# A change to a kernel

A Trainium2 kernel in raw Bass for eight cores. Each change is traced through the code before it is run; then its result is given, and at the end why.

## The inputs

From the reference program:

~~~python
kernel_name = 'mk_seq_postln_d1_jaxref_1024_f1c22a'
~~~

The reference program's inputs, by name, type and shape, before any split over the cores:

~~~text
L0_attn_src: float32 [2, 8192, 1024]
L0_attn_ln1_g: float32 [1024]
L0_attn_ln1_b: float32 [1024]
L0_attn_ln2_g: float32 [1024]
L0_attn_ln2_b: float32 [1024]
L0_attn_W1: float32 [1024, 4096]
L0_attn_b1: float32 [4096]
L0_attn_W2: float32 [4096, 1024]
L0_attn_b2: float32 [1024]
L0_ffn_Wg: float32 [8, 1024]
L0_ffn_bg: float32 [8]
L0_ffn_w1: float32 [8, 2048, 1024]
L0_ffn_w2: float32 [8, 1024, 1024]
~~~

## The kernel

This version passes the check below. Parts that the changes do not touch are left out, as marked.

~~~python
import numpy as np
import ml_dtypes
import concourse.bass as bass
import concourse.mybir as mybir
from concourse.bass_utils import run_bass_kernel_spmd
F32 = mybir.dt.float32
BF16 = mybir.dt.bfloat16
I32 = mybir.dt.int32
U32 = mybir.dt.uint32
AF = mybir.ActivationFunctionType
ALU = mybir.AluOpType
AX = mybir.AxisListType
NCORES = 8
T = 2048
HALO = 256
TH = T + 2 * HALO
D = 1024
DC = 8
H = 16
S = 8192
DFF = 4096
NHC = DFF // 128
NT = T // 128
NKT = TH // 128
NB = NT // 2
E = 8
MDFF = 2048
LN_EPS = 1e-5
CAP = 640
CT = CAP // 128
CH = CAP // 2
NSLOT = E * CAP
ROW = 1088
BIG = 4096.0
W_CT = 512
# ... lines 36 to 41 stand in the diff
    def __init__(self, nc, name):
        self.h = nc.alloc_semaphore(name)
        self.n = 0
    def inc(self, instr, k=1):
        instr.then_inc(self.h, k)
        self.n += k
        return (self.h, self.n)
    def now(self):
        return (self.h, self.n)
class Bump:
    def __init__(self, lo, hi):
        self.at, self.hi = lo, hi
    def take(self, nbytes):
        o = (self.at + 31) // 32 * 32
        self.at = o + nbytes
        assert self.at <= self.hi, (self.at, self.hi)
        return o
class Builder:
# ... lines 60 to 62 left out
        self.te, self.ve, self.se, self.sy, self.ge = nc.tensor, nc.vector, nc.scalar, nc.sync, nc.gpsimd
# ... lines 64 to 73 left out
    def wait(self, eng, *toks):
        for tok in toks:
            if tok is None:
                continue
            h, n = tok
            key = (eng.engine, id(h))
            if self.seen.get(key, 0) >= n:
                continue
            self.seen[key] = n
            eng.wait_ge(h, n)
    def dram(self):
        nc = self.nc
        def ext(name, shape, dt=F32):
            return nc.dram_tensor(name, shape, dt, kind="ExternalInput").ap()
        self.d_srcTB = ext("srcTB", [NKT, 128, DC, 128])
        self.d_srcP = ext("srcP", [TH, D])
        self.d_w1 = ext("w1", [D, DFF])
        self.d_w2 = ext("w2", [DFF, D])
        self.d_b1T = ext("b1T", [128, NHC])
        self.d_rows = ext("rows", [5, D])
        self.d_bg = ext("bg", [1, E])
        self.d_wgT = ext("wgT", [D, E])
        self.d_mw1 = ext("mw1", [E, D, MDFF])
        self.d_mw2 = ext("mw2", [E, D, D])
        self.d_ident = ext("identm", [128, 128], BF16)
        self.d_tri = ext("tri", [128, 2, 128], BF16)
        self.d_sut = ext("sut", [128, 128], BF16)
        self.d_vones = ext("vones", [128, NKT], BF16)
        self.d_misc = ext("misc", [128, 48])
# ... lines 103 to 108 stand in the diff
        def at(name, shape, dt, off):
            return nc.alloc_sbuf_tensor_at(name, shape, dt, offset=off).ap()
        cb = Bump(SBUF_BASE, SBUF_BASE + 4352)
# ... lines 112 to 114 left out
        self.IDENT = con("ident_s", [128, 128], BF16)
        self.TRI = con("tri_s", [128, 2, 128], BF16)
        self.SUT = con("sut_s", [128, 128], BF16)
        self.ONESB = con("onesb_s", [128, 128], BF16)
        self.WG = con("wg_s", [128, DC, E], F32)
        self.WGC = con("wgc_s", [128, DC, 2 * E], BF16)
        self.BG = con("bg_s", [128, E], F32)
        self.B1T = con("b1t_s", [128, NHC], F32)
        self.MISC = con("misc_s", [128, 48], F32)
        self.VONES = con("vones_s", [128, NKT], BF16)
# ... lines 125 to 132 left out
        self.BASEC = con("basec_s", [128, E], F32)
# ... lines 134 to 158 left out
        W2O = W1O + 65536
        RO = W2O + 65536
        self.W1 = at("w1_s", [128, DC, DFF], BF16, W1O)
        self.W2 = at("w2_s", [128, NHC, D], BF16, W2O)
        nb = Bump(RO, SBUF_END)
        u01 = nb.take(2 * 4096)
        g1o = nb.take(4096)
# ... lines 166 to 181 stand in the diff
                  at("u2", [128, D], F32, u23), at("u3", [128, D], F32, u23 + 4096)]
# ... lines 183 to 194 stand in the diff
        self.W2E = [at(f"w2e{k}", [128, DC, D], BF16, W2O + 16384 * k) for k in range(2)]
        w = Bump(W2O + 32768, W2O + 65536)
        self.XT = [at(f"xt{k}", [128, DC, CAP], BF16, w.take(DC * CAP * 2)) for k in range(2)]
# ... lines 198 to 212 left out
        self.PS = nc.alloc_psum_tensor("ps", [128, 8, 512], F32).ap()
        self.PSB = self.PS.bitcast(BF16)
    def sems(self):
# ... lines 216 to 224 stand in the diff
        self.cG1 = Ctr(nc, "c_g1")
        self.cG2 = Ctr(nc, "c_g2")
        self.cU = [Ctr(nc, f"c_u{k}") for k in range(4)]
        self.cAC = [Ctr(nc, f"c_ac{k}") for k in range(4)]
        self.cSB = [Ctr(nc, f"c_sb{k}") for k in range(2)]
        self.cXI = Ctr(nc, "c_xi")
# ... lines 231 to 236 stand in the diff
        self.cOS = [Ctr(nc, f"c_os{k}") for k in range(3)]
    def preload_set(self, name):
        from concourse.hw_specs import get_activation_tables
        names = list(get_activation_tables(self.nc.m.arch).keys())
        self.se.add_instruction(mybir.InstLoadActFuncSet(
            name=self.nc.get_next_instruction_name(), act_func_set_id=names.index(name),
            ins=[], outs=[]))
    def stats(self, k, src):
        ve, sV = self.ve, self.sV
        ve.bn_stats(self.ST[k][:, 0:6], src[:, 0:512])
        self.wait(ve, sV.inc(ve.bn_stats(self.ST[k][:, 6:12], src[:, 512:1024])))
        self.wait(ve, sV.inc(ve.bn_aggr(self.MV[k], self.ST[k])))
        return sV.inc(ve.tensor_scalar_add(self.VE[k], self.MV[k][:, 1:2], LN_EPS))
# ... lines 250 to 318 stand in the diff
        t = self.sT.inc(te.matmul(self.PS[:, 0, :], self.SRCB[0:64, 2, 0, :], self.SRCB[0:64, 0:4, 0, :],
# ... lines 320 to 330 left out
        self.v_negm = self.sV.inc(ve.tensor_scalar(self.NEGM, self.PS[:, 1, 0:1], -1.0, 24.0, ALU.mult, ALU.add))
    def attention(self):
        te, ve, se, sy, ge = self.te, self.ve, self.se, self.sy, self.ge
        sT, sV, sS = self.sT, self.sV, self.sS
        PS, ES = self.PS, self.ES
# ... lines 336 to 341 stand in the diff
            i, hp = divmod(n, 8)
            b0 = 3 * (n % 2)
            if hp == 0:
                self.wait(te, *(self.k_tok[i + j] for j in range(5)))
# ... lines 346 to 359 left out
        def ex(n):
            b0 = 3 * (n % 2)
            self.wait(se, t_qk[n])
            if n >= 4:
                self.wait(se, t_pv[n - 4])
            src = bass.AP(PS.tensor, PS.offset + 512 * b0, [[4096, 128], [896, 2], [1, 640]])
# ... lines 366 to 374 left out
        def pv(n):
            i, hp = divmod(n, 8)
            g = group(n)
            bank = 6 + g % 2
            if hp == 0:
                self.wait(te, *(self.vt_tok[i + j] for j in range(5)))
            if hp % 3 == 0 and g >= 2:
                self.wait(te, v_ev[g - 2])
            self.wait(te, v_mk[n])
            mm = None
            for hf in range(2):
                c0 = 65 * (2 * (hp % 3) + hf)
                for j in range(5):
                    mm = te.matmul(PS[:, bank, c0:c0 + 65],
                                   ES[:, n % 4, 640 * hf + 128 * j:640 * hf + 128 * j + 128],
# ... lines 390 to 395 stand in the diff
                return
            g = group(n)
            bank, k = 6 + g % 2, g % 2
            h0 = 6 * (hp // 3)
            nh = 6 if hp != 7 else 4
            p = PS[:, bank, 0:65 * nh].rearrange("p (h c) -> p h c", c=65)
            self.wait(ve, t_pv[n])
            self.wait(ve, sV.inc(ve.reciprocal(self.RD[k][:, 0:nh], p[:, :, 64])))
# ... lines 404 to 419 stand in the diff
                ex(n)
            if 0 <= n - 1 < NU:
# ... lines 422 to 424 left out
            if 0 <= n - 4 < NU:
# ... lines 426 to 436 stand in the diff
    def load_u(self, t, *free):
        sy = self.sy
        self.wait(sy, self.ys_tok[t], *free)
        self.u_tok[t] = self.cU[t % 4].inc(sy.dma_start(out=self.U[t % 4], in_=self.d_y[128 * t:128 * t + 128, :]), 16)
    def load_sb(self, t, *free):
        sy, ge = self.sy, self.ge
        self.wait(sy, *free)
        self.sbl_tok[t] = self.cSB[t % 2].inc(
            sy.dma_start(out=self.SB[t % 2], in_=self.d_srcP[HALO + 128 * t:HALO + 128 * t + 128, :]), 16)
    def add_sb(self, t):
        ge = self.ge
        self.wait(ge, self.sbl_tok[t], self.g2_tok)
        self.p_sb[t] = self.sP.inc(ge.tensor_add(self.SB[t % 2], self.SB[t % 2], self.B2L))
    def prep_stats(self, t):
        self.wait(self.ve, self.u_tok[t])
        k = t % 2
        self.p_r1[t] = self.rstd(k, self.stats(k, self.U[t % 4]))
    def prep_affine(self, t):
        ve, se, ge, sV = self.ve, self.se, self.ge, self.sV
        k, u = t % 2, self.U[t % 4]
        self.wait(ve, self.g1_tok)
# ... lines 458 to 469 stand in the diff
        mm = None
# ... lines 471 to 474 left out
    def prep_ut(self, t, *free):
        se = self.se
        self.t_ut[t] = self.transpose8(self.UBF, self.s_ub[t])
        self.wait(se, self.t_ut[t], *free)
        c = 128 * (t % 2)
        self.x_bank3 = self.s_ut[t] = self.sS.inc(
            se.copy(self.UT[:, :, c:c + 128], self.PSB[:, 3, :].rearrange("p (c n) -> p c n", c=DC)))
    def post(self, t):
# ... lines 483 to 489 stand in the diff
        self.wait(ve, sV.inc(ve.scalar_tensor_tensor(u, u, self.MV[k][:, 0:1], self.G2, ALU.subtract, ALU.mult)))
        self.wait(ve, p, self.p_sb[t])
        self.v_sb[t] = sV.inc(ve.scalar_tensor_tensor(u, u, self.RS[k], self.SB[t % 2], ALU.mult, ALU.add))
        self.wait(ve, self.v_sb[t])
        p = self.rstd(k, self.stats(k, u))
        self.wait(ve, p)
# ... lines 496 to 516 stand in the diff
            se.copy(self.HT, self.PSB[:, 3, :].rearrange("p (c n) -> p c n", c=DC)))
    def gate_lo(self, t):
        te, se = self.te, self.se
        self.wait(te, self.s_ht[t], self.v_cum.get(t - 1))
        mm = None
        for dc in range(DC):
            mm = te.matmul(self.PS[:, 2, 0:16], self.HT[:, dc, :], self.WGC[:, dc, :], start=(dc == 0), stop=False)
        t_h = self.sT.inc(mm)
        self.t_lo[t] = tok = self.transpose8(self.LO, self.v_lo[t])
        self.wait(se, tok, t_h)
        self.x_bank3 = self.s_lt[t] = self.sS.inc(
            se.copy(self.HT, self.PSB[:, 3, :].rearrange("p (c n) -> p c n", c=DC)))
    def gate_mm(self, t):
        te, ve, se, sV = self.te, self.ve, self.se, self.sV
        g, PS = self.G, self.PS
        self.wait(te, self.s_lt[t])
        mm = None
        for dc in range(DC):
            mm = te.matmul(PS[:, 2, 0:8], self.HT[:, dc, :], self.WGC[:, dc, 0:8], start=False, stop=(dc == DC - 1))
        self.t_glo[t] = self.sT.inc(mm)
        w = lambda ins: self.wait(ve, sV.inc(ins))
        iota = self.MISC[:, 0:16].rearrange("p (a e) -> p a e", a=2)
        self.wait(ve, self.t_glo[t])
# ... lines 540 to 545 left out
        s_ex = self.sS.inc(se.activation(g["ex"], g["df"], AF.Exp))
        w(ve.max_index(g["ix"], g["srt"], g["lg"]))
# ... lines 548 to 563 stand in the diff
        self.wait(ve, s_ex)
        w(ve.tensor_scalar_add(g["df"], g["ex"], 1.0))
        w(ve.reciprocal(g["w"][:, 0:1], g["df"]))
        w(ve.tensor_mul(g["w"][:, 1:2], g["ex"], g["w"][:, 0:1]))
# ... lines 568 to 580 stand in the diff
                out=self.d_xg, out_offset=bass.IndirectOffsetOnAxis(ap=self.SI[t % 2][:, a:a + 1], axis=0),
                in_=hii, in_offset=None, bounds_check=self.r_slot, oob_is_err=False), 16)
# ... lines 583 to 627 stand in the diff
                bank = n % 2
# ... lines 629 to 634 left out
                t1 = sT.inc(mm)
# ... lines 636 to 697 stand in the diff
        v_fl = sV.inc(ve.tensor_scalar(self.FLAG, g["df"], float(CAP), None, ALU.is_gt))
        for eng in (te, ve, se, sy, ge):
            self.wait(eng, v_fl)
        over = nc.values_load(self.FLAG[0:1, 0:1], min_val=0, max_val=1, skip_runtime_bounds_check_because="written as 0 or 1 by is_gt")
        with nc.If(over > 0):
            saved = dict(self.seen)
            self.dense()
# ... lines 705 to 728 stand in the diff
                out=self.XGI[e % 2],
# ... lines 730 to 738 left out
        na = nb = 0
        def transposes(e, t):
# ... lines 741 to 743 left out
            bank = 4 + 2 * r
# ... lines 745 to 747 left out
            if t == 0 and e >= 2:
                self.wait(te, t_w1[e - 2])
            mm = None
            for dc in range(DC):
# ... lines 752 to 760 stand in the diff
        for t in range(CT):
            transposes(0, t)
        s_sg, v_a = {}, {}
# ... lines 764 to 771 stand in the diff
                self.wait(ge, p0, xg_tok[e])
                if e >= 1:
                    self.wait(ge, *(gs_tok[CT * (e - 1) + x] for x in range(CT)))
                if gi >= 8:
                    self.wait(ge, gs_tok[gi - 8], v_o[gi - 8])
                ga_tok[gi] = self.cGA[sl].inc(ge.indirect_dma_start(
# ... lines 778 to 783 stand in the diff
                ra, rb = na % 2, nb % 2
                na += 1
# ... lines 786 to 807 left out
                if j == 0 and e >= 1:
                    self.wait(ve, t_w2[e - 1, CT - 1])
                v_a[n] = sV.inc(ve.tensor_mul(self.AB[:, j, :].rearrange("p (x n) -> p x n", x=2),
                                              self.SG[n % 2].rearrange("p (x n) -> p x n", x=2),
# ... lines 812 to 817 stand in the diff
                sl = gi % 8
                ra = na % 2
# ... lines 820 to 832 left out
                self.wait(ve, t_w2[e, t], ga_tok[gi])
# ... lines 834 to 844 left out
                def finish(gi=gi, sl=sl, q=q, p_r=p_r, k=k, t=t, e=e):
                    o = gi % 3
                    self.wait(ve, p_r, os_tok.get(gi - 3))
# ... lines 848 to 850 left out
                    os_tok[gi] = self.cOS[o].inc(ge.indirect_dma_start(
# ... lines 852 to 862 stand in the diff
            self.wait(ge, c.now())
        for c in self.cGS:
            self.wait(ge, c.now())
    def dense(self):
        nc = self.nc
        te, ve, se, sy, ge = self.te, self.ve, self.se, self.sy, self.ge
        fT, fV, fS, fP = (Ctr(nc, "f_" + x) for x in "tvsp")
        fD, fO = Ctr(nc, "f_d"), Ctr(nc, "f_o")
        PS, PSB = self.PS, self.PSB
        end_b = (self.t_f1end, self.t_f2end, self.v_cum[NT - 1], self.s_lt[NT - 1],
                 *(self.sc_tok[t] for t in (NT - 2, NT - 1)),
# ... lines 874 to 879 stand in the diff
            rows = self.d_acc[512 * c:512 * c + 512, :].rearrange("(t p) n -> p t n", p=128)
            self.wait(ge, t_end, v_end, o_tok)
            fD.inc(ge.dma_start(out=self.FX, in_=rows), 16)
            self.wait(ge, fD.now())
            d_x = fD.inc(ge.dma_start(out=self.FY, in_=rows), 16)
            self.wait(te, d_x)
            for t in range(4):
                if t:
                    self.wait(te, fS.now())
# ... lines 889 to 895 left out
            self.wait(te, fS.now())
            for e in range(E):
                self.wait(ge, t_end, v_end, d_x)
                fD.inc(ge.dma_start(out=W1E, in_=self.d_mw1[e].rearrange("(c p) n -> p c n", p=128)), 16)
                self.wait(ge, fD.now())
                d_w = fD.inc(ge.dma_start(out=W2E, in_=self.d_mw2[e].rearrange("(c p) n -> p c n", p=128)), 16)
                self.wait(te, d_w, v_end)
                for j in range(DC):
                    if j:
                        self.wait(te, fV.now())
# ... lines 906 to 912 left out
                    if j:
                        self.wait(se, fV.now())
# ... lines 915 to 917 left out
                self.wait(te, fV.now())
                for t in range(4):
                    if t:
                        self.wait(te, fV.now())
# ... lines 922 to 933 left out
            for t in range(4):
# ... lines 935 to 942 left out
                self.wait(sy, v_end)
                o_tok = fO.inc(sy.dma_start(out=self.d_out[512 * c + 128 * t:512 * c + 128 * t + 128, :], in_=self.FO), 16)
        self.wait(sy, o_tok)
# ... lines 946 to 950 left out
def make_inputs(core, X):
    bf = ml_dtypes.bfloat16
    b, t0 = core // 4, 2048 * (core % 4)
    src = np.asarray(X["L0_attn_src"][b], np.float32)
    pad = np.zeros((TH, D), np.float32)
    lo, hi = max(0, t0 - HALO), min(S, t0 + T + HALO)
# ... lines 957 to 960 left out
    k = np.arange(128)[:, None]
    q = np.arange(128)[None, :]
# ... lines 963 to 968 stand in the diff
# ... lines 969 to 995 left out
~~~

## The check

Each version is built for the chip and then run in the instruction-level simulator with its race detector on. The run must end, and the outputs must be finite and agree with the reference within bounds. A version can fail by a data race, a semaphore race, a deadlock, NaN or inf, wrong values, a read of memory that it has not written, or a refusal by the build. The simulator fills memory that was never written with NaN and refuses most reads of bytes that still belong to an earlier tile. The race detector takes semaphore waits and drains, with what follows from them, as order. Queue order serves between TensorE's matmuls and transposes, except in the row-tile case below; on another engine it does not order a compute instruction's write after an earlier compute instruction's read, whatever the distance. It also counts as data races, when nothing orders them, two engines on one PSUM bank and 32-partition quadrant, reads included; two matmuls from different row tiles of one tiling mode into one bank and quadrant; and two Pool instructions in which different Q7 cores both read or both write the same 16 partitions, the cores being counted from each operand's start partition. A wait on an engine's compute instruction covers its earlier compute instructions. Most reads of SBUF or PSUM bytes last written under another tensor's name are refused, padding included.

## Change 1, to the kernel above

~~~diff
--- before.py
+++ after.py
@@ -36,6 +36,7 @@
 W_F = 520
 W_S = 528
 W_T = 536
+PRE = (0, 1, 2, 4, 6)
 SBUF_BASE = 16512
 SBUF_END = 229376 - 64
 class Ctr:
@@ -103,6 +104,8 @@
         self.d_out = nc.dram_tensor("out", [T, D], F32, kind="ExternalOutput").ap()
         self.d_y = nc.dram_tensor("y_d", [T, D], F32, kind="Internal").ap()
         self.d_acc = nc.dram_tensor("acc_d", [T, D], F32, kind="Internal").ap()
+        self.d_pw1 = nc.dram_tensor("pw1_d", [len(PRE), 128, DC, MDFF], BF16, kind="Internal").ap()
+        self.d_pw2 = nc.dram_tensor("pw2_d", [len(PRE), 128, DC, D], BF16, kind="Internal").ap()
         self.d_xg = nc.dram_tensor("xg_d", [NSLOT, ROW // 2], I32, kind="Internal").ap()
     def sbuf(self):
         nc = self.nc
@@ -166,16 +169,17 @@
         b1o = nb.take(4096)
         self.G1 = at("g1_s", [128, D], F32, g1o)
         self.B1 = at("b1_s", [128, D], F32, b1o)
+        self.UBF = at("ubf", [128, D], BF16, nb.take(2048))
         RA = nb.at
         a = Bump(RA, SBUF_END)
         self.SRCB = at("srcb", [128, 7, DC, 128], BF16, a.take(7 * 2048))
         self.VTOK = at("vtok", [128, 7, H, 65], BF16, a.take(7 * 2080))
-        self.VST = at("vst", [128, 2, D], BF16, a.take(2 * 2048))
-        self.ES = at("es", [128, 4, 1280], BF16, a.take(4 * 2560))
-        self.Y = at("ya", [128, 3, D], F32, a.take(3 * 4096))
-        self.TMP = at("tmpa", [128, 2, 384], F32, a.take(2 * 1536))
-        self.ONESF = at("onesf_s", [1, 128], F32, W2O)
-        self.IDENTF = at("identf_s", [128, 128], F32, W2O + 512)
+        self.SF = at("sf", [128, 6, D], F32, a.take(6 * 4096))
+        x = Bump(W2O + 49152, W2O + 65536)
+        self.ES = at("es", [128, 4, 1280], BF16, x.take(4 * 2560))
+        self.TMP = at("tmpa", [128, 2, 384], F32, x.take(2 * 1536))
+        self.ONESF = at("onesf_s", [1, 128], F32, x.take(512))
+        self.IDENTF = at("identf_s", [128, 128], F32, x.take(512))
         b = Bump(RA, SBUF_END)
         u23 = b.take(2 * 4096)
         self.U = [at("u0", [128, D], F32, u01), at("u1", [128, D], F32, u01 + 4096),
@@ -183,12 +187,12 @@
         self.HQ = at("hq", [128, NHC, 256], BF16, b.take(16384))
         self.UT = at("ut", [128, DC, 256], BF16, b.take(4096))
         self.G2 = at("g2_s", [128, D], F32, b.take(4096))
-        self.B2 = at("b2_s", [128, D], F32, b.take(4096))
+        self.B2F = at("b2f_s", [3, D], F32, u23 + 4096)
+        self.B2R = at("b2r_s", [3, D], BF16, b.take(2048))
         self.B2L = at("b2l_s", [128, D], F32, b.take(4096))
         self.SB = [at(f"sb{k}", [128, D], F32, b.take(4096)) for k in range(2)]
         self.HII = [at(f"hi{k}", [128, ROW // 2], I32, b.take(ROW * 2)) for k in range(2)]
         self.HI = [x.bitcast(BF16) for x in self.HII]
-        self.UBF = at("ubf", [128, D], BF16, b.take(2048))
         self.LO = at("lo", [128, D], BF16, b.take(2048))
         self.HT = at("ht", [128, DC, 128], BF16, b.take(2048))
         self.W1E = [at(f"w1e{k}", [128, DC, MDFF], BF16, W1O + 32768 * k) for k in range(2)]
@@ -216,9 +220,11 @@
         nc = self.nc
         self.sT, self.sV, self.sS, self.sP = (Ctr(nc, "s_" + x) for x in "tvsp")
         self.cC = Ctr(nc, "c_const")
+        self.cI = Ctr(nc, "c_ident")
+        self.cB2 = Ctr(nc, "c_b2")
+        self.cPW = [Ctr(nc, f"c_pw{k}") for k in range(len(PRE))]
+        self.cSF = [Ctr(nc, f"c_sf{k}") for k in range(6)]
         self.cK = [Ctr(nc, f"c_k{k}") for k in range(7)]
-        self.cV = [Ctr(nc, f"c_v{k}") for k in range(2)]
-        self.cYL = [Ctr(nc, f"c_yl{k}") for k in range(3)]
         self.cYS = [Ctr(nc, f"c_ys{k}") for k in range(3)]
         self.cW1 = Ctr(nc, "c_w1")
         self.cW2 = Ctr(nc, "c_w2")
@@ -231,6 +237,8 @@
         self.cSC = [Ctr(nc, f"c_sc{k}") for k in range(2)]
         self.cE1 = [Ctr(nc, f"c_e1{k}") for k in range(2)]
         self.cE2 = [Ctr(nc, f"c_e2{k}") for k in range(2)]
+        self.cD1 = [Ctr(nc, f"c_d1{k}") for k in range(2)]
+        self.cD2 = [Ctr(nc, f"c_d2{k}") for k in range(2)]
         self.cXG = [Ctr(nc, f"c_xg{k}") for k in range(2)]
         self.cGA = [Ctr(nc, f"c_ga{k}") for k in range(8)]
         self.cGS = [Ctr(nc, f"c_gs{k}") for k in range(8)]
@@ -250,69 +258,54 @@
     def rstd(self, k, v_ve):
         self.wait(self.ge, v_ve)
         return self.sP.inc(self.ge.tensor_tensor(self.RS[k], self.VE[k], self.MH, ALU.pow))
-    def load_key_tile(self, kt, *free):
+    def load_key(self, kt, *free):
         ge = self.ge
         self.wait(ge, *free)
         self.k_tok[kt] = self.cK[kt % 7].inc(ge.dma_start(out=self.SRCB[:, kt % 7], in_=self.d_srcTB[kt]), 16)
-        if kt >= 2:
-            self.wait(ge, self.vt_tok[kt - 2])
-        self.vs_tok[kt] = self.cV[kt % 2].inc(
-            ge.dma_start(out=self.VST[:, kt % 2], in_=self.d_srcP[128 * kt:128 * kt + 128, :]), 16)
-    def build_v(self, kt):
+    def load_sf(self, kt, *free):
+        sy = self.sy
+        self.wait(sy, *free)
+        self.sf_tok[kt] = self.cSF[kt % 6].inc(
+            sy.dma_start(out=self.SF[:, kt % 6], in_=self.d_srcP[128 * kt:128 * kt + 128, :]), 16)
+    def build_v(self, kt, *free):
         ge, sl = self.ge, kt % 7
-        self.wait(ge, self.vs_tok[kt], self.v_const)
+        self.wait(ge, *free)
+        self.wait(ge, self.sf_tok[kt], self.v_const)
         ge.tensor_copy(self.VTOK[:, sl, :, 64:65], self.VONES[:, kt:kt + 1].unsqueeze(1).broadcast_to([128, H, 1]))
         self.vt_tok[kt] = self.sP.inc(ge.tensor_copy(
-            self.VTOK[:, sl, :, 0:64], self.VST[:, kt % 2].rearrange("p (h d) -> p h d", h=H)))
+            self.VTOK[:, sl, :, 0:64], self.SF[:, kt % 6].rearrange("p (h d) -> p h d", h=H)))
     def load_w(self, i):
         if i < 8:
             r = self.d_w1.rearrange("(c p) n -> p c n", p=128)
             self.w1_tok = self.cW1.inc(self.ge.dma_start(out=self.W1[:, i, :], in_=r[:, i, :]), 16)
         else:
             j = 4 * (i - 8)
-            if i == 8:
-                self.wait(self.ge, self.v_negm)
             r = self.d_w2.rearrange("(c p) n -> p c n", p=128)
             self.w2_tok = self.cW2.inc(self.ge.dma_start(out=self.W2[:, j:j + 4, :], in_=r[:, j:j + 4, :]), 16)
-    def load_y(self, i, *free):
-        self.wait(self.sy, *free)
-        self.y_tok[i] = self.cYL[i % 3].inc(self.sy.dma_start(
-            out=self.Y[:, i % 3], in_=self.d_srcP[HALO + 128 * i:HALO + 128 * i + 128, :]), 16)
     def prologue(self):
         te, ve, se, sy, ge = self.te, self.ve, self.se, self.sy, self.ge
-        self.k_tok, self.vs_tok, self.vt_tok, self.y_tok = {}, {}, {}, {}
-        c = self.cC
-        for out, in_ in ((self.IDENT, self.d_ident), (self.VONES, self.d_vones), (self.TRI, self.d_tri),
-                         (self.SUT, self.d_sut), (self.B1T, self.d_b1T), (self.MISC, self.d_misc),
-                         (self.WG, self.d_wgT.rearrange("(c p) e -> p c e", p=128)),
-                         (self.BG, self.d_bg.broadcast_to([128, E]))):
-            self.v_const = c.inc(sy.dma_start(out=out, in_=in_), 16)
-        for i in range(3):
-            self.load_y(i)
-        self.cG1.inc(sy.dma_start(out=self.G1, in_=self.d_rows[0:1, :].broadcast_to([128, D])), 16)
-        self.g1_tok = self.cG1.inc(sy.dma_start(out=self.B1, in_=self.d_rows[1:2, :].broadcast_to([128, D])), 16)
+        self.k_tok, self.sf_tok, self.vt_tok = {}, {}, {}
         for kt in (2, 0, 1, 3, 4):
-            self.k_tok[kt] = self.cK[kt].inc(ge.dma_start(out=self.SRCB[:, kt], in_=self.d_srcTB[kt]), 16)
-        for kt in range(5):
-            if kt >= 2:
-                self.wait(ge, self.vt_tok[kt - 2])
-            self.vs_tok[kt] = self.cV[kt % 2].inc(
-                ge.dma_start(out=self.VST[:, kt % 2], in_=self.d_srcP[128 * kt:128 * kt + 128, :]), 16)
-            if kt >= 1:
-                self.build_v(kt - 1)
-        self.build_v(4)
-        self.load_key_tile(5)
-        self.load_key_tile(6)
+            self.load_key(kt)
+        v_ident = self.cI.inc(sy.dma_start(out=self.IDENT, in_=self.d_ident), 16)
+        self.cC.inc(sy.dma_start(out=self.VONES, in_=self.d_vones), 16)
+        self.v_const = self.cC.inc(sy.dma_start(out=self.TRI, in_=self.d_tri), 16)
+        for kt in range(6):
+            self.load_sf(kt)
+        for kt in range(3):
+            self.build_v(kt)
+        self.load_key(5)
+        for kt in range(3, 5):
+            self.build_v(kt)
+        self.load_key(6)
+        for kt in (6, 7):
+            self.load_sf(kt, self.vt_tok[kt - 6])
         ve.memset(self.ONESF, 1.0)
         ve.memset(self.ONESB, 1.0)
         ve.memset(self.MH, -0.5)
         ve.memzero(self.CZ)
         ve.memset(self.CO, 1.0)
-        self.wait(ve, self.v_const)
-        ve.tensor_copy(self.BASEC, self.MISC[:, 24:32])
-        self.wait(ve, self.sV.inc(ve.tensor_copy(self.WGC[:, :, 0:E], self.WG)))
-        self.sV.inc(ve.scalar_tensor_tensor(self.WGC[:, :, E:2 * E], self.WGC[:, :, 0:E], -1.0, self.WG,
-                                            ALU.mult, ALU.add))
+        self.wait(ve, v_ident)
         v_id = self.sV.inc(ve.tensor_copy(self.IDENTF, self.IDENT))
         self.preload_set("exp_and_others")
         self.wait(te, *(self.k_tok[k] for k in (0, 1, 2, 3)))
@@ -336,6 +329,7 @@
         NU = NT * 8
         t_qk, t_pv, s_ex, v_mk, v_ev = {}, {}, {}, {}, {}
         self.wait(se, self.v_negm)
+        self.wait(ve, self.v_const)
         self.wait(te, self.v_negm)
         tri = self.TRI.unsqueeze(1).broadcast_to([128, 2, 2, 128])
         def qk(n):
@@ -390,6 +384,13 @@
                                    self.VTOK[:, (i + j) % 7, 2 * hp + hf, :],
                                    start=(j == 0), stop=(j == 4))
             t_pv[n] = sT.inc(mm)
+        def load_consts():
+            for out, in_ in ((self.SUT, self.d_sut), (self.B1T, self.d_b1T), (self.MISC, self.d_misc),
+                             (self.WG, self.d_wgT.rearrange("(c p) e -> p c e", p=128)),
+                             (self.BG, self.d_bg.broadcast_to([128, E]))):
+                self.c2_tok = self.cG1.inc(sy.dma_start(out=out, in_=in_), 16)
+            self.cG1.inc(sy.dma_start(out=self.G1, in_=self.d_rows[0:1, :].broadcast_to([128, D])), 16)
+            self.g1_tok = self.cG1.inc(sy.dma_start(out=self.B1, in_=self.d_rows[1:2, :].broadcast_to([128, D])), 16)
         def evict(n):
             i, hp = divmod(n, 8)
             if hp not in (2, 5, 7):
@@ -404,16 +405,21 @@
             tmp = self.TMP[:, k, 0:64 * nh].rearrange("p (h c) -> p h c", c=64)
             v_ev[g] = sV.inc(ve.tensor_mul(tmp, p[:, :, 0:64],
                                            self.RD[k][:, 0:nh].unsqueeze(2).broadcast_to([128, nh, 64])))
-            self.wait(ve, v_ev[g], self.y_tok[i])
-            y = self.Y[:, i % 3, 64 * h0:64 * (h0 + nh)]
+            self.wait(ve, v_ev[g], self.sf_tok[i + 2], self.vt_tok[i + 2])
+            y = self.SF[:, (i + 2) % 6, 64 * h0:64 * (h0 + nh)]
             v = sV.inc(ve.tensor_add(y, y, self.TMP[:, k, 0:64 * nh]))
             if hp == 7:
                 self.wait(sy, v)
                 self.ys_tok[i] = self.cYS[i % 3].inc(
-                    sy.dma_start(out=self.d_y[128 * i:128 * i + 128, :], in_=self.Y[:, i % 3]), 16)
-                if i + 3 < NT:
-                    self.load_y(i + 3, self.ys_tok[i])
+                    sy.dma_start(out=self.d_y[128 * i:128 * i + 128, :], in_=self.SF[:, (i + 2) % 6]), 16)
+                if i == 0:
+                    load_consts()
+                if i + 8 < NKT:
+                    self.load_sf(i + 8, self.ys_tok[i])
+                if i in (3, 4):
+                    self.load_u(i - 3)
         self.ys_tok = {}
+        self.u_tok, self.p_r1, self.v_u = {}, {}, {}
         for n in range(NU + 4):
             if n < NU:
                 qk(n)
@@ -426,11 +432,19 @@
                 evict(n - 4)
             if n % 8 == 3 and n < NU:
                 i = n // 8
-                self.load_w(i)
                 if i + 5 < NKT:
-                    self.build_v(i + 5)
+                    self.build_v(i + 5, t_pv[8 * (i - 1) - 1] if i >= 2 else None)
                 if i >= 1 and i + 6 < NKT:
-                    self.load_key_tile(i + 6, t_pv[8 * i - 1])
+                    self.load_key(i + 6, t_qk[8 * i - 1])
+                if i < 12:
+                    self.load_w(i)
+                elif i >= 14:
+                    self.load_w(i - 2)
+            if n == NU - 12:
+                self.prep_stats(0)
+                self.prep_stats(1)
+            if n in (NU - 8, NU - 4):
+                self.prep_affine((n - NU + 8) // 4)
         self.t_attn = t_pv[NU - 1]
         self.s_attn = s_ex[NU - 1]
         self.v_attn = sV.now()
@@ -458,12 +472,10 @@
         self.wait(ve, sV.inc(ve.scalar_tensor_tensor(u, u, self.MV[k][:, 0:1], self.G1, ALU.subtract, ALU.mult)))
         self.wait(ve, self.p_r1[t])
         self.v_u[t] = sV.inc(ve.scalar_tensor_tensor(u, u, self.RS[k], self.B1, ALU.mult, ALU.add))
+    def prep_cast(self, t):
+        se = self.se
         self.wait(se, self.v_u[t], self.t_ut.get(t - 1))
-        self.s_ub[t] = self.sS.inc(se.copy(self.UBF, u))
-    def prep_res(self, t):
-        ge = self.ge
-        self.wait(ge, self.s_ub[t], self.g2_tok)
-        self.p_ur[t] = self.sP.inc(ge.tensor_add(self.U[t % 4], self.U[t % 4], self.B2))
+        self.s_ub[t] = self.sS.inc(se.copy(self.UBF, self.U[t % 4]))
     def transpose8(self, src, *toks):
         te = self.te
         self.wait(te, *toks, self.x_bank3)
@@ -483,7 +495,7 @@
         ve, se, sy, sV = self.ve, self.se, self.sy, self.sV
         k, u = 2 + t % 2, self.U[t % 4]
         b = 4 + 2 * (t % 2)
-        self.wait(ve, self.t_f2[t], self.p_ur[t])
+        self.wait(ve, self.t_f2[t], self.s_ub[t])
         self.v_f2[t] = sV.inc(ve.tensor_add(u, u, self.PS[:, b:b + 2, :].rearrange("p b n -> p (b n)")))
         self.wait(ve, self.v_f2[t])
         p = self.rstd(k, self.stats(k, u))
@@ -496,21 +508,19 @@
         self.v_x1[t] = sV.inc(ve.tensor_scalar(u, u, self.MV[k][:, 0:1], self.RS[k], ALU.subtract, ALU.mult))
         self.wait(sy, self.v_x1[t])
         self.ac_tok[t] = self.cAC[t % 4].inc(sy.dma_start(out=self.d_acc[128 * t:128 * t + 128, :], in_=u), 16)
-        self.wait(se, self.v_x1[t], self.sc_tok.get(t - 2), self.xi_tok)
-        self.s_hi[t] = self.sS.inc(se.copy(self.HI[t % 2][:, 0:D], u))
-        if t % 2 == 0:
-            self.low(t)
         if t + 2 < NT:
             self.load_sb(t + 2, self.v_sb[t])
             self.add_sb(t + 2)
+    def hi_cast(self, t):
+        se = self.se
+        self.wait(se, self.v_x1[t], self.sc_tok.get(t - 2), self.xi_tok if t % 2 else None)
+        self.s_hi[t] = self.sS.inc(se.copy(self.HI[t % 2][:, 0:D], self.U[t % 4]))
     def low(self, t):
         ve = self.ve
         self.wait(ve, self.s_hi[t], self.t_lo.get(t - 1))
         self.v_lo[t] = self.sV.inc(ve.tensor_sub(self.LO, self.U[t % 4], self.HI[t % 2][:, 0:D]))
     def gate_hi(self, t):
         se = self.se
-        if t % 2:
-            self.low(t)
         tok = self.transpose8(self.HI[t % 2], self.s_hi[t])
         self.wait(se, tok, self.t_glo.get(t - 1))
         self.x_bank3 = self.s_ht[t] = self.sS.inc(
@@ -548,16 +558,12 @@
         w(ve.tensor_copy(g["ixf"], g["ix"][:, 0:2]))
         w(ve.tensor_tensor(g["oh"], iota, g["ixf"].unsqueeze(2).broadcast_to([128, 2, E]), ALU.is_equal))
         v_ind = sV.inc(ve.tensor_add(g["ind"], g["oh"][:, 0, :], g["oh"][:, 1, :]))
-        self.wait(te, v_ind)
-        te.matmul(PS[:, 2, 16:24], self.SUT, g["ind"], start=True, stop=True)
-        t_c = self.sT.inc(te.matmul(PS[:, 2, 24:32], self.ONESB, g["ind"], start=False, stop=True,
-                                    skip_group_check=True))
         sV.inc(ve.tensor_tensor(g["mm"][:, 0:1], g["ixf"][:, 0:1], g["ixf"][:, 1:2], ALU.min))
         w(ve.tensor_tensor(g["mm"][:, 1:2], g["ixf"][:, 0:1], g["ixf"][:, 1:2], ALU.max))
         w(ve.tensor_tensor(g["ohm"], iota, g["mm"].unsqueeze(2).broadcast_to([128, 2, E]), ALU.is_equal))
         hii = self.HII[t % 2]
         hif = hii.bitcast(F32)
-        self.wait(ve, self.sc_tok.get(t - 2), self.xi_tok)
+        self.wait(ve, self.sc_tok.get(t - 2), self.xi_tok if t % 2 else self.v_hi0)
         sV.inc(ve.tensor_scalar(hii[:, W_F:W_F + 16].rearrange("p (a e) -> p a e", a=2), g["ohm"],
                                 self.MISC[:, 32 + t:33 + t], BIG, ALU.mult, ALU.add))
         sV.inc(ve.tensor_scalar(hii[:, W_T:W_T + 1], self.MISC[:, 32 + t:33 + t], BIG, None, ALU.add))
@@ -568,13 +574,22 @@
         w(ve.tensor_mul(g["ow"], g["oh"], g["w"].unsqueeze(2).broadcast_to([128, 2, E])))
         w(ve.tensor_add(self.CTALL[:, t, :], g["ow"][:, 0, :], g["ow"][:, 1, :]))
         sV.inc(ve.tensor_copy(hif[:, W_CT:W_CT + 8], self.CTALL[:, t, :]))
+        self.v_ind[t] = v_ind
+    def gate_cnt(self, t):
+        te, ve, ge, sV = self.te, self.ve, self.ge, self.sV
+        g, PS = self.G, self.PS
+        hii = self.HII[t % 2]
+        w = lambda ins: self.wait(ve, sV.inc(ins))
+        self.wait(te, self.v_ind[t])
+        te.matmul(PS[:, 2, 16:24], self.SUT, g["ind"], start=True, stop=True)
+        t_c = self.sT.inc(te.matmul(PS[:, 2, 24:32], self.ONESB, g["ind"], start=False, stop=True,
+                                    skip_group_check=True))
         self.wait(ve, t_c)
         w(ve.tensor_add(g["sl"], PS[:, 2, 16:24], self.BASEC))
         self.v_cum[t] = sV.inc(ve.tensor_add(self.BASEC, PS[:, 2, 24:32], self.BASEC))
         w(ve.tensor_mul(g["so"], g["oh"], g["sl"].unsqueeze(1).broadcast_to([128, 2, E])))
         w(ve.tensor_reduce(g["sf"], g["so"], AX.X, ALU.add))
         v_si = sV.inc(ve.tensor_copy(self.SI[t % 2], g["sf"]))
-        ge = self.ge
         self.wait(ge, v_si, self.s_hi[t], self.xi_tok)
         for a in range(2):
             self.sc_tok[t] = self.cSC[t % 2].inc(ge.indirect_dma_start(
@@ -583,45 +598,62 @@
     def ffn(self):
         te, ve, se, sy, ge = self.te, self.ve, self.se, self.sy, self.ge
         sT, sV, sS = self.sT, self.sV, self.sS
-        self.u_tok, self.sbl_tok, self.p_sb, self.p_r1, self.v_u, self.s_ub = {}, {}, {}, {}, {}, {}
-        self.p_ur, self.t_ut, self.s_ut, self.t_f2, self.v_f2, self.v_sb = {}, {}, {}, {}, {}, {}
-        self.v_x1, self.ac_tok, self.s_hi, self.v_lo, self.t_lo, self.s_ht = {}, {}, {}, {}, {}, {}
-        self.s_lt, self.t_glo, self.v_cum, self.sc_tok = {}, {}, {}, {}
+        self.sbl_tok, self.p_sb, self.s_ub, self.t_ut, self.s_ut, self.t_f2 = {}, {}, {}, {}, {}, {}
+        self.v_f2, self.v_sb, self.v_x1, self.ac_tok, self.s_hi, self.v_lo = {}, {}, {}, {}, {}, {}
+        self.t_lo, self.s_ht, self.s_lt, self.t_glo, self.v_ind, self.v_cum, self.sc_tok = {}, {}, {}, {}, {}, {}, {}
         self.x_bank3 = None
         after_a = (self.t_attn, self.s_attn, self.v_attn)
-        self.load_u(0)
-        self.load_u(1)
-        self.wait(sy, *after_a, *(self.ys_tok[i] for i in range(NT - 3, NT)))
-        for o, r in ((self.G2, 2), (self.B2L, 3), (self.B2, 4)):
+        last_ys = tuple(self.ys_tok[i] for i in range(NT - 3, NT))
+        for e in (te, se, sy, ge):
+            self.wait(e, *after_a)
+        for e in (ve, sy):
+            self.wait(e, *after_a, *last_ys)
+        self.load_w(14)
+        self.load_w(15)
+        self.cB2.inc(sy.dma_start(out=self.B2F, in_=self.d_rows[4:5, :].broadcast_to([3, D])), 16)
+        for o, r in ((self.G2, 2), (self.B2L, 3)):
             self.g2_tok = self.cG2.inc(sy.dma_start(out=o, in_=self.d_rows[r:r + 1, :].broadcast_to([128, D])), 16)
+        self.load_u(2)
         self.load_sb(0)
         self.load_sb(1)
-        self.wait(ve, *after_a, self.ys_tok[NT - 1], self.ys_tok[NT - 2], self.ys_tok[NT - 3])
-        hi1 = self.HII[1]
-        ve.memset(self.HII[0], 0)
-        sV.inc(ve.memset(hi1[:, 0:W_F], 0))
-        v_in = sV.inc(ve.memset(hi1[:, W_F:ROW // 2], int(BIG)))
-        self.xi_tok = None
-        self.wait(sy, v_in)
-        self.xi_tok = self.cXI.inc(sy.dma_start(
+        for t in (0, 1):
+            self.prep_cast(t)
+            self.prep_ut(t)
+        sV.inc(ve.memset(self.HII[0], 0))
+        self.v_hi0 = sV.now()
+        sV.inc(ve.memset(self.HII[1][:, 0:W_F], 0))
+        v_in = sV.inc(ve.memset(self.HII[1][:, W_F:ROW // 2], int(BIG)))
+        self.wait(ve, self.c2_tok)
+        ve.tensor_copy(self.BASEC, self.MISC[:, 24:32])
+        self.wait(ve, sV.inc(ve.tensor_copy(self.WGC[:, :, 0:E], self.WG)))
+        sV.inc(ve.scalar_tensor_tensor(self.WGC[:, :, E:2 * E], self.WGC[:, :, 0:E], -1.0, self.WG,
+                                       ALU.mult, ALU.add))
+        lo = self.LO[0:3, :]
+        self.wait(ve, self.cB2.now())
+        for k in range(3):
+            self.wait(ve, sV.inc(ve.tensor_copy(lo, self.B2F)))
+            m = self.MISC[0:3, 16 + k:17 + k]
+            if k == 0:
+                sV.inc(ve.tensor_scalar(self.B2R, lo, m, None, ALU.mult))
+            else:
+                sV.inc(ve.scalar_tensor_tensor(self.B2R, lo, m, self.B2R, ALU.mult, ALU.add))
+            self.wait(ve, sV.inc(ve.tensor_sub(self.B2F, self.B2F, lo)))
+        v_b2 = sV.now()
+        self.load_u(3, v_b2)
+        self.wait(se, v_in, self.c2_tok)
+        self.xi_tok = self.cXI.inc(se.dma_start(
             out=self.d_xg.rearrange("(t p) c -> p t c", p=128),
             in_=self.HII[1].unsqueeze(1).broadcast_to([128, NSLOT // 128, ROW // 2])), 16)
-        self.load_u(2)
-        self.load_u(3)
-        self.wait(se, *after_a)
-        self.wait(ge, *after_a)
-        for t in (0, 1):
-            self.prep_stats(t)
-        for t in (0, 1):
-            self.prep_affine(t)
-            self.prep_ut(t)
-            self.prep_res(t)
-            self.add_sb(t)
+        self.add_sb(0)
+        self.add_sb(1)
         self.wait(te, self.w1_tok)
+        precast = self.precast_list()
         s_h = {}
-        t_f1end = None
         for b in range(NB):
             ta, tb = 2 * b, 2 * b + 1
+            pa, pb = ta - 2, tb - 2
+            na, nb = ta + 2, tb + 2
+            more = b + 1 < NB
             self.wait(te, self.s_ut[ta], self.s_ut[tb])
             for hc in range(NHC):
                 n = b * NHC + hc
@@ -636,62 +668,117 @@
                 self.wait(se, t1)
                 s_h[n] = sS.inc(se.activation(self.HQ[:, hc, :], self.PS[:, bank, 0:256], AF.Relu,
                                               bias=self.B1T[:, hc:hc + 1]))
-                t_f1end = t1
+                self.t_f1end = t1
                 if b > 0:
                     if hc == 0:
-                        self.post(tb - 2)
+                        self.post(pb)
                     if hc == 1:
-                        self.gate_hi(ta - 2)
+                        self.gate_hi(pa)
                     if hc == 4:
-                        self.gate_lo(ta - 2)
+                        self.gate_lo(pa)
                     if hc == 7:
-                        self.gate_mm(ta - 2)
-                    if hc == 16:
-                        self.gate_hi(tb - 2)
-                    if hc == 19:
-                        self.gate_lo(tb - 2)
-                    if hc == 22:
-                        self.gate_mm(tb - 2)
-                if b + 1 < NB and hc == 24:
+                        self.gate_mm(pa)
+                    if hc == 12:
+                        self.gate_cnt(pa)
+                        self.hi_cast(pb)
+                        self.low(pb)
+                    if hc == 14:
+                        self.gate_hi(pb)
+                    if hc == 17:
+                        self.gate_lo(pb)
+                    if hc == 20:
+                        self.gate_mm(pb)
+                    if hc == 24:
+                        self.gate_cnt(pb)
+                    if hc == 4 and precast:
+                        precast.pop(0)()
+                if more and hc == 15:
                     if b > 0:
-                        self.load_u(ta + 2, self.ac_tok[ta - 2], self.s_hi[ta - 2], self.v_lo[ta - 2])
-                        self.load_u(tb + 2, self.ac_tok[tb - 2], self.s_hi[tb - 2], self.v_lo[tb - 2])
-                    self.prep_stats(ta + 2)
-                    self.prep_stats(tb + 2)
-                    self.prep_affine(ta + 2)
-            self.wait(te, self.w2_tok)
+                        self.load_u(na, self.ac_tok[pa], self.s_hi[pa], self.v_lo[pa])
+                        self.load_u(nb, self.ac_tok[pb], self.s_hi[pb], self.v_lo[pb])
+                if more and hc == 21:
+                    self.prep_stats(na)
+                    self.prep_affine(na)
+                if more and hc == 26:
+                    self.prep_stats(nb)
+                    self.prep_affine(nb)
+            self.wait(te, self.w2_tok, v_b2)
             for k, t in enumerate((ta, tb)):
                 if t >= 2:
                     self.wait(te, self.v_f2[t - 2])
+                if k == 1:
+                    self.post(ta)
+                for hf in range(2):
+                    te.matmul(self.PS[:, 4 + 2 * k + hf, :], self.ONESB[0:3, :], self.B2R[:, 512 * hf:512 * hf + 512],
+                              start=True, stop=False)
                 mm = None
                 for hc in range(NHC):
                     self.wait(te, s_h[b * NHC + hc])
                     for hf in range(2):
                         mm = te.matmul(self.PS[:, 4 + 2 * k + hf, :], self.HQ[:, hc, 128 * k:128 * k + 128],
-                                       self.W2[:, hc, 512 * hf:512 * hf + 512], start=(hc == 0), stop=(hc == NHC - 1))
-                    if b + 1 < NB and hc == 10:
-                        if k == 0:
-                            self.prep_ut(ta + 2, t_f1end)
-                            self.prep_res(ta + 2)
-                            self.prep_affine(tb + 2)
-                        else:
-                            self.prep_ut(tb + 2)
-                            self.prep_res(tb + 2)
+                                       self.W2[:, hc, 512 * hf:512 * hf + 512], start=False, stop=(hc == NHC - 1))
+                    if hc == 7:
+                        self.t_f2q = [sT.inc(mm)]
+                    if hc == 15:
+                        self.t_f2q.append(sT.inc(mm))
+                    if more and k == 0:
+                        if hc == 2:
+                            self.prep_cast(na)
+                        if hc == 8:
+                            self.prep_ut(na, self.t_f1end)
+                        if hc == 16:
+                            self.prep_cast(nb)
+                        if hc == 22:
+                            self.prep_ut(nb)
+                    if k == 1:
+                        if hc == 4 and precast:
+                            precast.pop(0)()
+                        if hc == 22:
+                            self.hi_cast(ta)
+                            self.low(ta)
+                        if not more and hc == 25:
+                            self.gate_hi(ta)
+                        if not more and hc == 28:
+                            self.gate_lo(ta)
                 self.t_f2[t] = sT.inc(mm)
-                if k == 0:
-                    self.post(ta)
-        self.post(NT - 1)
-        for t in (NT - 2, NT - 1):
-            self.gate_hi(t)
-            self.gate_lo(t)
-            self.gate_mm(t)
-        self.t_f1end, self.t_f2end = t_f1end, self.t_f2[NT - 1]
+        while precast:
+            precast.pop(0)()
+        ta, tb = NT - 2, NT - 1
+        self.post(tb)
+        self.gate_mm(ta)
+        self.gate_cnt(ta)
+        self.hi_cast(tb)
+        self.low(tb)
+        self.gate_hi(tb)
+        self.gate_lo(tb)
+        self.gate_mm(tb)
+        self.gate_cnt(tb)
+        self.t_f2end = self.t_f2[NT - 1]
+    def precast_list(self):
+        ge = self.ge
+        def part(x, w, lo, hi):
+            def go():
+                src, dst = ((self.d_mw1, self.d_pw1), (self.d_mw2, self.d_pw2))[w]
+                self.pw_tok[x] = self.cPW[x].inc(ge.dma_start(
+                    out=dst[x][:, lo:hi, :],
+                    in_=src[PRE[x]].rearrange("(c p) n -> p c n", p=128)[:, lo:hi, :]), 16)
+            return go
+        self.pw_tok = {}
+        out = []
+        for x in range(len(PRE)):
+            out += [part(x, 0, 0, 4), part(x, 0, 4, 8), part(x, 1, 0, 8)]
+        return out
     def moe_entry(self):
         nc = self.nc
         te, ve, se, sy, ge = self.te, self.ve, self.se, self.sy, self.ge
         sV = self.sV
         g = self.G
         self.preload_set("silu_and_others")
+        self.e1_tok, self.e2_tok = {}, {}
+        for e in (0, 1):
+            self.load_w1e(e, self.t_f1end)
+        for e in (0, 1):
+            self.load_w2e(e, self.t_f2q[e])
         self.wait(ve, sV.now())
         self.wait(ve, sV.inc(ve.tensor_sub(g["sl"], self.BASEC, self.MISC[:, 24:32])))
         self.wait(ve, sV.inc(ve.tensor_reduce(g["df"], g["sl"], AX.X, ALU.max)))
@@ -705,24 +792,37 @@
             self.seen = saved
         with nc.Else():
             self.sparse()
-    def load_expert(self, e, *free):
-        ge, k = self.ge, e % 2
-        self.wait(ge, *free)
-        self.e1_tok[e] = self.cE1[k].inc(
-            ge.dma_start(out=self.W1E[k], in_=self.d_mw1[e].rearrange("(c p) n -> p c n", p=128)), 16)
-        self.e2_tok[e] = self.cE2[k].inc(
-            ge.dma_start(out=self.W2E[k], in_=self.d_mw2[e].rearrange("(c p) n -> p c n", p=128)), 16)
+    def load_w1e(self, e, *free):
+        if e in PRE:
+            self.wait(self.sy, self.pw_tok[PRE.index(e)], *free)
+            self.e1_tok[e] = self.cE1[e % 2].inc(
+                self.sy.dma_start(out=self.W1E[e % 2], in_=self.d_pw1[PRE.index(e)]), 16)
+            return []
+        def part(c):
+            def go():
+                self.wait(self.ge, *free)
+                self.e1_tok[e] = self.cD1[e % 2].inc(self.ge.dma_start(
+                    out=self.W1E[e % 2][:, c:c + 2, :],
+                    in_=self.d_mw1[e].rearrange("(c p) n -> p c n", p=128)[:, c:c + 2, :]), 16)
+            return go
+        return [part(c) for c in (0, 2, 4, 6)]
+    def load_w2e(self, e, *free):
+        if e in PRE:
+            self.wait(self.sy, self.pw_tok[PRE.index(e)], *free)
+            self.e2_tok[e] = self.cE2[e % 2].inc(
+                self.sy.dma_start(out=self.W2E[e % 2], in_=self.d_pw2[PRE.index(e)]), 16)
+            return
+        self.wait(self.ge, *free)
+        self.e2_tok[e] = self.cD2[e % 2].inc(self.ge.dma_start(
+            out=self.W2E[e % 2], in_=self.d_mw2[e].rearrange("(c p) n -> p c n", p=128)), 16)
     def sparse(self):
         te, ve, se, sy, ge = self.te, self.ve, self.se, self.sy, self.ge
         sT, sV, sS, sP = self.sT, self.sV, self.sS, self.sP
         PS, PSB = self.PS, self.PSB
-        self.e1_tok, self.e2_tok = {}, {}
         xg_tok, ga_tok, gs_tok, os_tok = {}, {}, {}, {}
         t_xt, s_xt, t_w1, t_w2, v_y, v_o = {}, {}, {}, {}, {}, {}
         end_b = (self.t_f2end, self.v_cum[NT - 1], self.s_lt[NT - 1], self.sc_tok[NT - 1], self.sc_tok[NT - 2],
                  *(self.ac_tok[t] for t in range(NT - 4, NT)))
-        self.load_expert(0, self.t_f1end, self.t_f2end)
-        self.load_expert(1)
         def load_xg(e, *free):
             self.wait(sy, *free)
             xg_tok[e] = self.cXG[e % 2].inc(sy.dma_start(
@@ -752,9 +852,13 @@
                 mm = te.matmul(PSB[:, bank, 128 * dc:128 * dc + 128], self.XGS[e % 2][:, t, 128 * dc:128 * dc + 128],
                                self.IDENT, is_transpose=True, start=True, stop=True)
             t_xt[e, t] = sT.inc(mm)
-            self.wait(se, t_xt[e, t])
-            s_xt[e, t] = sS.inc(se.copy(self.XT[e % 2][:, :, 128 * t:128 * t + 128],
-                                        PSB[:, bank, :].rearrange("p (c n) -> p c n", c=DC)))
+            xt, src = self.XT[e % 2][:, :, 128 * t:128 * t + 128], PSB[:, bank, :].rearrange("p (c n) -> p c n", c=DC)
+            if e == 0 and t % 2:
+                self.wait(ve, t_xt[e, t])
+                s_xt[e, t] = sV.inc(ve.tensor_copy(xt, src))
+            else:
+                self.wait(se, t_xt[e, t])
+                s_xt[e, t] = sS.inc(se.copy(xt, src))
             ring_b[r] = [s_xt[e, t]]
         self.wait(se, *end_b)
         self.wait(ve, *end_b)
@@ -764,8 +868,6 @@
         pend = []
         for e in range(E):
             k = e % 2
-            if e >= 1 and e + 1 < E:
-                self.load_expert(e + 1, t_w1[e - 1], t_w2[e - 1, CT - 1])
             for t in range(CT):
                 gi = CT * e + t
                 sl = gi % 8
@@ -778,6 +880,8 @@
                     out=self.GA[sl], out_offset=None, in_=self.d_acc,
                     in_offset=bass.IndirectOffsetOnAxis(ap=self.XGI[k][:, t, W_T:W_T + 1], axis=0),
                     bounds_check=self.r_tok, oob_is_err=False), 16)
+            if e >= 1 and e + 1 < E and e + 1 not in PRE:
+                self.load_w2e(e + 1, t_w2[e - 1, CT - 1])
             self.wait(te, self.e1_tok[e], *(s_xt[e, t] for t in range(CT)))
             for j in range(DC):
                 n = DC * e + j
@@ -812,6 +916,7 @@
                                               PS[:, bb:bb + 2, 0:CH]))
                 ring_b[rb] = [v_a[n]]
             t_w1[e] = sT.now()
+            parts = self.load_w1e(e + 2, t_w1[e]) if e + 2 < E else []
             self.wait(te, self.e2_tok[e])
             for t in range(CT):
                 gi = CT * e + t
@@ -852,11 +957,15 @@
                         out=self.d_out, out_offset=bass.IndirectOffsetOnAxis(ap=self.XGI[k][:, t, W_S + e:W_S + e + 1], axis=0),
                         in_=self.OS[o], in_offset=None, bounds_check=self.r_tok, oob_is_err=False), 16)
                 pend.append(finish)
+                if parts:
+                    parts.pop(0)()
                 if len(pend) > 1:
                     pend.pop(0)()
             while pend:
                 pend.pop(0)()
             if e + 2 < E:
+                if e + 2 in PRE:
+                    self.load_w2e(e + 2, t_w2[e, CT - 1])
                 load_xg(e + 2, t_xt[e, CT - 1], v_y[CT * e + CT - 1],
                         *(gs_tok[CT * e + t] for t in range(CT)), *(os_tok[CT * e + t] for t in range(CT)))
         for c in self.cOS:
@@ -874,6 +983,7 @@
                  *(self.ac_tok[t] for t in range(NT - 4, NT)))
         for eng in (te, ve, se, sy, ge):
             self.wait(eng, *end_b)
+        self.wait(ge, *self.e1_tok.values(), *self.e2_tok.values())
         W1E, W2E = self.W1E[0], self.W2E[0]
         o_tok = t_end = v_end = None
         for c in range(4):
@@ -963,6 +1073,7 @@
     tri = np.stack([(k >= q), (k <= q)], axis=1).astype(np.float32).astype(bf)
     misc = np.zeros((128, 48), np.float32)
     misc[:, 0:16] = np.tile(np.arange(8), 2)[None, :]
+    misc[0:3, 16:19] = np.eye(3)
     misc[:, 24:32] = (np.arange(8) * CAP)[None, :]
     misc[:, 32:48] = np.arange(16)[None, :] * 128 + np.arange(128)[:, None] - BIG
     f = lambda n: np.asarray(X[n], np.float32)
~~~

### Trace

1. The hunks in order.
 - Constants and DRAM: `PRE`, `d_pw1`, `d_pw2`.
 - SBUF: `UBF` moves before `RA`. `SF` (6 slots) replaces `VST` and `Y`. `ES`, `TMP`, `ONESF` and `IDENTF` move to W2O+49152. `B2F` lies on `U[3]`, and `B2R` is new.
 - Semaphores: `cI`, `cB2`, `cPW`, `cSF`, `cD1`, `cD2`.
 - Prologue and attention: `load_key`, `load_sf`, `build_v`, a new `load_w` schedule, `load_consts` on `cG1`, early `load_u`, `prep_stats` and `prep_affine`.
 - FFN: B2 enters as a K=3 matmul; `prep_cast`, `hi_cast` and `gate_cnt` are split off; order and the `xi` DMA change.
 - MoE: weights precast to DRAM, early loads, ge parts, some `XT` copies on ve; `misc[0:3,16:19]`.

2. Space. Region a was 58592 bytes and is now 14336+14560+24576 = 53472. Region b was 59648 and is now 55552, while `RA` rises by 2048, so the printed sums shrink. The x block is 10240+3072+512+512 = 14336, under 16384.

3. Does `load_w` hit `ES`? W2 row hc lies at 2048·hc. Trips i=0..11 issue 0..11 and i=14,15 issue 12,13, so W2 rows end at hc 23, byte 49152, exactly below `ES`. Rows 24..31 come from `load_w(14)` and `load_w(15)`, after ge waits `after_a`, which covers PE, ACT and DVE. `w2_tok` is 128, all eight DMAs. Disjoint and ordered.

4. `SF` by hand. Tile kt sits in slot kt%6. Tiles 6 and 7 wait `vt_tok[0]` and `vt_tok[1]`. Block i adds into tile i+2 after `self.sf_tok[i + 2], self.vt_tok[i + 2]`, so the Pool read precedes the write. Load i+8 waits `ys_tok[i]`. Block 0 stores slot 2 and tile 8 follows; block 11 loads tile 19 into slot 1, where tile 13 was. `build_v(19)` is issued at n=115, its load at n=99. Row offset 128(i+2) equals HALO+128i. Correct.

5. `VTOK` and `SRCB`. `build_v(7)` at i=2 writes slot 0 and waits `t_pv[7]`, the last reader of tile 0. `load_key(7)` at i=1 waits `t_qk[7]`. At i=14, `build_v(19)` replaces tile 12 and waits `t_pv[103]`. Each matches its last reader.

6. `c2_tok` is `cG1` at 80, while G1 and B1 raise the same semaphore to 112. Can se's wait for 80 be met by the wrong DMA? The Trainium skill's DMA page warns of exactly this sharing. ve waits `g1_tok` (112) in `prep_affine(0)` at n=120. `v_attn` is taken later, and se waits `after_a` before `self.wait(se, v_in, self.c2_tok)`. All 112 have landed by then. ve's own wait for 80 is skipped because 112 was seen. No ambiguity is left.

7. Early `prep`: `load_u(0)` and `load_u(1)` are issued at i=3,4 into u01, outside region a, after `ys_tok[0]` and `ys_tok[1]`. ge's rstd at n=116 follows `build_v(19)`, which needs `t_pv[103]`, older work. No cycle.

8. Entry to the FFN. ve and sy wait the last three stores; `cYS[0]` at 96 includes block 12. se writes `UT` at RA+24576..28672, below `SF` at 28896, so it needs only `after_a`. `HII` memsets are by ve, after the stores. `B2F` is written by sy, and `load_u(3, v_b2)` follows its last use.

9. B2 split. k=0: lo = bf16(B2F), row 0 kept by the `MISC` mask; B2F −= lo. k=1,2 likewise, each step waited. The rows sum to B2, and `ONESB[0:3]` times `B2R` adds them. `start=True` clears each of banks 4..7 once, and the FFN matmuls use `start=False`. te waits `v_b2` and `v_f2[t - 2]`. The K=3 tile and the full-array matmuls are not two row tiles of one mode. Values hold.

10. `prep_res` is gone, and with it ve's `p_ur` wait, which carried `g2_tok`. `post(0)` reads `self.G2` before waiting `p_sb[0]`. Who orders the G2 DMA? ge runs `add_sb(0)` after `g2_tok`; `rstd` for tile 2 comes later on ge, and ve waits that in `prep_affine(2)` at b=0, hc 21, before `post(0)` at k=1. A wait on a ge compute instruction covers ge's earlier compute instructions. The removed wait is replaced transitively. The write of `u` against the cast is closed by `s_ub[t]`.

11. U slots. At b=1, hc 15, `load_u(4)` waits `ac_tok[0]`, set in `post(0)` at b=0, k=1, and `s_hi[0]` and `v_lo[0]`, set at b=0, k=1, hc 22. `load_u(5)` needs `s_hi[1]` and `v_lo[1]`, set at hc 12. Both exist. `prep_ut(na)` waits `t_f1end`; `prep_ut(nb)` follows it on se.

12. Gate. `gate_cnt(pa)` at hc 12 precedes `gate_mm(pb)` at hc 20, so the single `G` survives. te waits `v_ind` before writing bank 2, after ve's logit use. `gate_lo(pb)` waits `v_cum[pa]`. `LO` waits `t_lo` of t−1. Bank 3 stays chained through `x_bank3`. In the last block `gate_lo(14)` at hc 28 waits `v_cum[13]`, from hc 24. No circular wait.

13. `HII`. The `xi` DMA reads only `HII[1]`; odd tiles wait `xi_tok` and even ones `v_hi0` or se's `v_in`. Every scatter waits `xi_tok`. `SI` reuse is covered by `sc_tok[t-2]`.

14. Precast: 15 parts, 16 pop places, ge-issued as the Trainium skill requires of a casting DMA. `pw_tok` is 48, all three parts. `load_w1e` on sy moves bf16 to bf16. W1E 0/1 wait `t_f1end`. W2E[0] covers hc 0..7 and waits the k=1, hc 7 token; W2E[1] covers 8..15 and waits hc 15.

15. Experts: e=1 creates four ge parts for 3, popped in five t trips; W2 of 3 is issued at e=2 after `t_w2[1,4]`. Experts 4 and 6 go through sy at the ends of 2 and 4; 5 and 7 repeat the ge form. `cD1[1]` grows 64, 128, 192, each waited by te before the next issue. `XT` copies on ve for e=0 follow `wait(ve, *end_b)`, with `ring_b` and `s_xt` carrying the token.

16. Lines 198 to 212, the other MoE buffers, are left out; nothing printed conflicts. The riskiest access is `post(0)` reading `G2`, closed by ve's wait on `p_r1[2]`. Next is se's wait at 80, closed by `v_attn`. No fault was met, so a pass is forecast, with some doubt for the size of the change.

Verdict before the run: it passes the check (chance of passing: 80 in 100).

### Result

The version passed the check. It also gave the right result on a Trainium2 chip.

## Why change 1 passed

A near version failed with a semaphore race:

~~~text
SemaphoreRace: DVE (I-4263) waits for semaphore $125 c_ys0 >= 80, which can be met by SP (I-3570) (incremented it to 80) and also by SP (I-4248) (incremented it to 96): on hardware the wait may pass after either.
~~~

From that version to this one:

~~~diff
--- before.py
+++ after.py
@@ -238,4 +238,6 @@
         self.cE1 = [Ctr(nc, f"c_e1{k}") for k in range(2)]
         self.cE2 = [Ctr(nc, f"c_e2{k}") for k in range(2)]
+        self.cD1 = [Ctr(nc, f"c_d1{k}") for k in range(2)]
+        self.cD2 = [Ctr(nc, f"c_d2{k}") for k in range(2)]
         self.cXG = [Ctr(nc, f"c_xg{k}") for k in range(2)]
         self.cGA = [Ctr(nc, f"c_ga{k}") for k in range(8)]
@@ -602,5 +604,5 @@
         self.x_bank3 = None
         after_a = (self.t_attn, self.s_attn, self.v_attn)
-        last_ys = tuple(self.ys_tok[i] for i in range(NT - 6, NT))
+        last_ys = tuple(self.ys_tok[i] for i in range(NT - 3, NT))
         for e in (te, se, sy, ge):
             self.wait(e, *after_a)
@@ -800,5 +802,5 @@
             def go():
                 self.wait(self.ge, *free)
-                self.e1_tok[e] = self.cE1[e % 2].inc(self.ge.dma_start(
+                self.e1_tok[e] = self.cD1[e % 2].inc(self.ge.dma_start(
                     out=self.W1E[e % 2][:, c:c + 2, :],
                     in_=self.d_mw1[e].rearrange("(c p) n -> p c n", p=128)[:, c:c + 2, :]), 16)
@@ -812,5 +814,5 @@
             return
         self.wait(self.ge, *free)
-        self.e2_tok[e] = self.cE2[e % 2].inc(self.ge.dma_start(
+        self.e2_tok[e] = self.cD2[e % 2].inc(self.ge.dma_start(
             out=self.W2E[e % 2], in_=self.d_mw2[e].rearrange("(c p) n -> p c n", p=128)), 16)
     def sparse(self):
~~~

The easiest place to break is the handover of the `SF` slots to region b. The code fixes the counts. Store i uses `self.cYS[i % 3]`, so block 12 brings `c_ys0` to 80 and block 15 brings it to 96. Blocks 13 and 14 bring the other two counters to 80.

Up to i = 11, `self.load_sf(i + 8, self.ys_tok[i])` makes SP wait for each store before its semaphore's next one. From i = 12, `if i + 8 < NKT` is false (12 + 8 = 20 = `NKT`). Store 15 is therefore issued with nothing confirming store 12.

The near version's `range(NT - 6, NT)` included `ys_tok[12]`. That is the DVE wait `c_ys0 >= 80` in the message, which SP's increment to 80 or to 96 can meet. The rule is the message's. The Trainium skill's DMA page gives the ground: two DMAs in flight on one semaphore let partial completions fill a count.

`range(NT - 3, NT)` waits only for the final totals 80, 80 and 96. Each needs every increment, so store 12 is covered by 96. SP takes the same waits before its later `load_u` calls, and `self.seen` then drops their smaller ones.

The near version also kept the `ge` weight loads on `cE1` and `cE2`. The message does not name them, and that difference alone was not run.

The trace in hindsight. Step 8 decided it: "`cYS[0]` at 96 includes block 12" is right. It did not ask whether a wait for 80 would be ambiguous, and step 16 ranked `G2` and the wait at 80 on `cG1` higher.

Step 14 is false in "16 pop places": the `hc == 4` pop in the first loop lies under `if b > 0`, giving 7, and the `k == 1` pop gives 8, so 15, equal to the 15 parts.

Step 15 is false in "Experts 4 and 6 go through sy at the ends of 2 and 4": that holds for W2 only. W1 is issued right after `t_w1[e] = sT.now()`, before the t loop.

Step 16 could not check the other MoE buffers, because their lines are left out; the doubt it states is for the size of the change. The pass shows no fault in those buffers.

To carry over. When a reload that waited for each store is skipped for the last trips, list which DMAs can be in flight on each shared semaphore, and check that each later wait asks for its final total, or that every increment it does not count is already known to the waiting engine, or is ordered after the wait or after the increments it counts.
